# Swap-product add of the S4 stage moved from GpSimd to VectorE through a PSUM buffer, and the low halves of the weight split moved to GpSimd

A Trainium2 kernel in raw Bass, reviewed for correctness before it was run.

## The reference

~~~python
import numpy as np
import jax
import jax.numpy as jnp
def _softmax(x, axis=-1):
    return jax.nn.softmax(x, axis=axis)
def _gelu(x):
    return jax.nn.gelu(x, approximate=True)
def _silu(x):
    return jax.nn.silu(x)
def _sigmoid(x):
    return jax.nn.sigmoid(x)
def _layernorm(x, axis=-1, eps=1e-05):
    m = jnp.mean(x, axis=axis, keepdims=True)
    v = jnp.var(x, axis=axis, keepdims=True)
    return (x - m) / jnp.sqrt(v + eps)
def _scatter_add(tgt, idx, src, axis=0):
    return tgt.at[idx].add(src)
def _segment_sum(src, seg, n):
    return jax.ops.segment_sum(src, seg, n)
kernel_name = 'mk_vit_tower_d1_tok_img4096_r4_5c1ca8'
def setup_inputs(seed: int=0):
    np.random.seed(seed)
    _w = jnp.asarray
    def _rec_inputs():
        import jax
        import jax.numpy as jnp
        _rk = jax.random.key(seed)
        x = -0.0064186 + 0.999588 * jax.random.normal(jax.random.fold_in(_rk, 1), (64, 128, 64, 2), jnp.float32)
        return x
    x = _rec_inputs()
    def _L0_tok_setup():
        import jax, jax.numpy as jnp
        import numpy as np
        import math
        H, N, C, L_VAL = (128, 64, 1, 1024)
        EPS = 1e-07
        def _reciprocal(x, epsilon):
            xc = jnp.conj(x)
            return xc / (x * xc + epsilon)
        key = jax.random.key(seed)
        k1, k2, k3 = jax.random.split(key, 3)
        log_dt = math.log(0.001) + jax.random.uniform(k1, (H,), dtype=jnp.float32) * (math.log(0.1) - math.log(0.001))
        log_dt = jnp.tile(log_dt[:, None], (1, 2))
        lam_im = jax.random.normal(k2, (N,), dtype=jnp.float32)
        Lambda = jnp.stack([-0.5 * jnp.ones((N,), jnp.float32), lam_im], axis=-1)
        W = jax.random.normal(k3, (C, H, N, 2), dtype=jnp.float32)
        return {'log_dt': log_dt, 'Lambda': Lambda, 'W': W, 'L': L_VAL}
    _L0_tok_all = _L0_tok_setup()
    _L0_tok_in = {k: v for k, v in _L0_tok_all.items() if k in ('log_dt', 'Lambda')}
    del _L0_tok_all
    def _L0_attn_setup():
        import jax, jax.numpy as jnp
        import numpy as np
        import math
        B, T, D_IN, D_OUT = (2, 512, 1024, 1024)
        N_HEADS, N_KV = (32, 8)
        HEAD_DIM = D_OUT // N_HEADS
        GROUP_SIZE = N_HEADS // N_KV
        ROPE_BASE = 500000.0
        CTX = 512
        def _rope_tables(head_dim, base, seq_len):
            inv_freq = 1.0 / base ** (jnp.arange(0, head_dim, 2, dtype=jnp.float32) / head_dim)
            t = jnp.arange(seq_len, dtype=jnp.float32)
            freqs = jnp.einsum('i,j->ij', t, inv_freq)
            return (jnp.cos(freqs), jnp.sin(freqs))
        def _apply_rope(x, cos, sin):
            x1, x2 = jnp.split(x, 2, axis=-1)
            c = cos[None, None]
            s = sin[None, None]
            return jnp.concatenate([x1 * c - x2 * s, x1 * s + x2 * c], axis=-1)
        key = jax.random.key(seed)
        ks = jax.random.split(key, 5)
        scale = 0.02
        return {'x': jax.random.normal(ks[0], (B, T, D_IN), dtype=jnp.float32), 'Wq': jax.random.normal(ks[1], (D_IN, D_OUT), dtype=jnp.float32) * scale, 'Wk': jax.random.normal(ks[2], (D_IN, N_KV * HEAD_DIM), dtype=jnp.float32) * scale, 'Wv': jax.random.normal(ks[3], (D_IN, N_KV * HEAD_DIM), dtype=jnp.float32) * scale, 'Wo': jax.random.normal(ks[4], (D_OUT, D_OUT), dtype=jnp.float32) * scale}
    _L0_attn_all = _L0_attn_setup()
    _L0_attn_in = {k: v for k, v in _L0_attn_all.items() if k in ('Wq', 'Wk', 'Wv', 'Wo')}
    del _L0_attn_all
    def _L0_ffn_setup():
        import jax, jax.numpy as jnp
        import numpy as np
        ALPHA = 32
        R = 16
        SCALING = ALPHA / R
        key = jax.random.key(seed)
        k1, k2, k3, k4 = jax.random.split(key, 4)
        B_, S, D = (4, 512, 1024)
        H, r, O = (8, R, 1024)
        x = jax.random.normal(k1, (B_, S, D), dtype=jnp.float32)
        A = jax.random.normal(k2, (H, r, D), dtype=jnp.float32) * 0.02
        Bm = jax.random.normal(k3, (H, O, r), dtype=jnp.float32) * 0.02
        Wr = jax.random.normal(k4, (H, D), dtype=jnp.float32) * 0.02
        br = jnp.zeros((H,), dtype=jnp.float32)
        return {'x': x, 'A': A, 'B': Bm, 'Wr': Wr, 'br': br}
    _L0_ffn_all = _L0_ffn_setup()
    _L0_ffn_in = {k: v for k, v in _L0_ffn_all.items() if k in ('A', 'B', 'Wr', 'br')}
    del _L0_ffn_all
    return {'x': x, 'L0_tok_log_dt': _L0_tok_in['log_dt'], 'L0_tok_Lambda': _L0_tok_in['Lambda'], 'L0_attn_Wq': _L0_attn_in['Wq'], 'L0_attn_Wk': _L0_attn_in['Wk'], 'L0_attn_Wv': _L0_attn_in['Wv'], 'L0_attn_Wo': _L0_attn_in['Wo'], 'L0_ffn_A': _L0_ffn_in['A'], 'L0_ffn_B': _L0_ffn_in['B'], 'L0_ffn_Wr': _L0_ffn_in['Wr'], 'L0_ffn_br': _L0_ffn_in['br']}
def reference(x, L0_tok_log_dt, L0_tok_Lambda, L0_attn_Wq, L0_attn_Wk, L0_attn_Wv, L0_attn_Wo, L0_ffn_A, L0_ffn_B, L0_ffn_Wr, L0_ffn_br):
    import jax
    import jax.numpy as jnp
    def _L0_tok_ref(log_dt, Lambda, W, L):
        import jax, jax.numpy as jnp
        import numpy as np
        import math
        H, N, C, L_VAL = (128, 64, 1, 1024)
        EPS = 1e-07
        def _reciprocal(x, epsilon):
            xc = jnp.conj(x)
            return xc / (x * xc + epsilon)
        Lam = Lambda[:, 0] + 1j * Lambda[:, 1]
        Wc = W[..., 0] + 1j * W[..., 1]
        dt = jnp.exp(log_dt)
        dt_Lambda = dt[:, None, 0] * Lambda[None, :, 0] + 1j * (dt[:, None, 1] * Lambda[None, :, 1])
        pos = jnp.arange(L, dtype=jnp.float32)
        gt0 = (Lam.real > 0).astype(dt_Lambda.real.dtype)
        P_max = jax.lax.stop_gradient(dt_Lambda * (gt0 * (L - 1)))
        dt_Lambda_neg = dt_Lambda * (1 - 2 * gt0)
        num = jnp.exp(dt_Lambda_neg) - 1
        den = jnp.exp(dt_Lambda_neg * L) - 1
        Wc = Wc * num * _reciprocal(den * Lam, EPS)
        P = dt_Lambda[..., None] * pos - P_max[..., None]
        K = jnp.einsum('chn,hnl->chl', Wc, jnp.exp(P))
        return K.real.astype(jnp.float32)
    def _L0_attn_ref(x, Wq, Wk, Wv, Wo):
        import jax, jax.numpy as jnp
        import numpy as np
        import math
        B, T, D_IN, D_OUT = (2, 512, 1024, 1024)
        N_HEADS, N_KV = (32, 8)
        HEAD_DIM = D_OUT // N_HEADS
        GROUP_SIZE = N_HEADS // N_KV
        ROPE_BASE = 500000.0
        CTX = 512
        def _rope_tables(head_dim, base, seq_len):
            inv_freq = 1.0 / base ** (jnp.arange(0, head_dim, 2, dtype=jnp.float32) / head_dim)
            t = jnp.arange(seq_len, dtype=jnp.float32)
            freqs = jnp.einsum('i,j->ij', t, inv_freq)
            return (jnp.cos(freqs), jnp.sin(freqs))
        def _apply_rope(x, cos, sin):
            x1, x2 = jnp.split(x, 2, axis=-1)
            c = cos[None, None]
            s = sin[None, None]
            return jnp.concatenate([x1 * c - x2 * s, x1 * s + x2 * c], axis=-1)
        b, t, _ = x.shape
        cos, sin = _rope_tables(HEAD_DIM, ROPE_BASE, t)
        q = (x @ Wq).reshape(b, t, N_HEADS, HEAD_DIM).transpose(0, 2, 1, 3)
        k = (x @ Wk).reshape(b, t, N_KV, HEAD_DIM).transpose(0, 2, 1, 3)
        v = (x @ Wv).reshape(b, t, N_KV, HEAD_DIM).transpose(0, 2, 1, 3)
        q = _apply_rope(q, cos, sin)
        k = _apply_rope(k, cos, sin)
        k_h = jnp.repeat(k, GROUP_SIZE, axis=1)
        v_h = jnp.repeat(v, GROUP_SIZE, axis=1)
        scores = jnp.einsum('bhqd,bhkd->bhqk', q, k_h) / math.sqrt(HEAD_DIM)
        causal = jnp.triu(jnp.ones((t, t), dtype=bool), k=1)
        scores = jnp.where(causal[None, None], jnp.finfo(scores.dtype).min, scores)
        attn = jax.nn.softmax(scores, axis=-1)
        ctx = jnp.einsum('bhqk,bhkd->bhqd', attn, v_h)
        ctx = ctx.transpose(0, 2, 1, 3).reshape(b, t, D_OUT)
        return ctx @ Wo
    def _L0_ffn_ref(x, A, B, Wr, br):
        import jax, jax.numpy as jnp
        import numpy as np
        ALPHA = 32
        R = 16
        SCALING = ALPHA / R
        H = A.shape[0]
        router_logits = jnp.einsum('bsd,hd->bsh', x, Wr) + br
        scores = H * jax.nn.softmax(router_logits, axis=-1)
        low = jnp.einsum('bsd,hrd->bshr', x, A)
        out = jnp.einsum('bshr,hor,bsh->bso', low, B, scores)
        return SCALING * out
    h = _L0_tok_ref(L0_tok_log_dt, L0_tok_Lambda, x, 1024)
    h = h + _L0_attn_ref(_layernorm(h, axis=-1), L0_attn_Wq, L0_attn_Wk, L0_attn_Wv, L0_attn_Wo)
    h = h + _L0_ffn_ref(_layernorm(h, axis=-1), L0_ffn_A, L0_ffn_B, L0_ffn_Wr, L0_ffn_br)
    return h
_drawn_inputs = setup_inputs
def setup_inputs(seed=0):
    import zlib
    import numpy as np
    out = dict(_drawn_inputs(seed))
    spreads = {'L0_ffn_br': (0.0, 0.1)}
    factors = {}
    for name, (base, spread) in spreads.items():
        noise = np.random.default_rng([zlib.crc32(name.encode()), seed]).standard_normal(out[name].shape)
        drawn = base * np.exp(spread * noise) if base else spread * noise
        out[name] = jnp.asarray(drawn.astype(out[name].dtype))
    for name, factor in factors.items():
        out[name] = (out[name] * factor).astype(out[name].dtype)
    return out
~~~

## The kernel before

This version passed the check below.

Parts that the change does not touch are left out, as marked.

~~~python
from contextlib import ExitStack
import concourse.bass as bass
import numpy as np
from concourse import mybir
f32 = mybir.dt.float32
f16 = mybir.dt.float16
ALU = mybir.AluOpType
ACT = mybir.ActivationFunctionType
AX = mybir.AxisListType
P = 128
NB = 64
T = 128
D = 1024
NS = 64
H, G, HD = 32, 8, 32
HG = H // G
KC = D // P
NF, R = 8, 16
AW = NF * R + NF
WS = 64.0
INV_WS = 1.0 / WS
LN_EPS = 1e-5
RECIP_EPS = 1e-7
HALF = D // 2
RP = 4
FFN_SCALE = 2.0 * NF
ROPE_BASE = 500000.0
TOPS = 4
QROW = D // TOPS
DIG = 16
SEG = 16
NPOS = DIG + SEG
TOP_ORDER = (0, 2, 1, 3)
LENGTHS = 2 + TOPS
TC = 16
CHUNKS = T // TC
WIN = 4
WINDOWS = T // WIN
PER_CHUNK = TC // WIN
XT = 8
ZR = 4
HR = 2
XR = 3
XWR = 4
MAGIC = 12582912.0
INV_2PI = 0.15915494309189535
TWO_PI_HI = 6.28125
TWO_PI_LO = 2.0 * float(np.pi) - 6.28125
PI_SAFE = 3.1415925
C_IDENT, C_MASK = 0, 128
C_QC, C_QS, C_KC, C_KS = 256, 288, 320, 352
C_POS = 384
C_END = C_POS + NPOS
C_LEN = C_END + 2
C_DEL = C_LEN + LENGTHS
C_RE = C_DEL + LENGTHS
C_IM, C_NRE, C_SIGN = C_RE + 1, C_RE + 2, C_RE + 3
C_N = C_RE + 4
def constants():
# ... lines 60 to 72 left out
    c[:, C_LEN:C_LEN + LENGTHS] = [1, D] + [QROW * q for q in TOP_ORDER]
    c[:, C_DEL:C_DEL + LENGTHS] = [0, 0] + [QROW * (TOPS - 1 - 2 * q) for q in TOP_ORDER]
    c[:NS, C_RE] = 1.0
    c[NS:, C_IM] = 1.0
# ... lines 77 to 80 left out
def vit_layer(nc, x, log_dt, lam, wq, wk, wv, wo, aw, bm, br, consts, h0, out):
    with ExitStack() as keep:
        def sbk(name, shape, dt=f32):
            return keep.enter_context(nc.sbuf_tensor(name, shape, dt))
        W = {
            "cst": sbk("cst", [P, C_N]),
            "br_all": sbk("br_all", [P, NF]),
            "wq_hi": sbk("wq_hi", [P, KC, D], f16), "wq_lo": sbk("wq_lo", [P, KC, D], f16),
            "wo_hi": sbk("wo_hi", [P, KC, D], f16), "wo_lo": sbk("wo_lo", [P, KC, D], f16),
            "wkv_hi": sbk("wkv_hi", [P, KC, 512], f16), "wkv_lo": sbk("wkv_lo", [P, KC, 512], f16),
            "aw_hi": sbk("aw_hi", [P, KC, AW], f16), "aw_lo": sbk("aw_lo", [P, KC, AW], f16),
            "bm_hi": sbk("bm_hi", [P, D], f16), "bm_lo": sbk("bm_lo", [P, D], f16),
        }
        s4_stage(nc, x, log_dt, lam, wq, wk, wv, wo, aw, bm, br, consts, h0, W)
        layer_stage(nc, h0, out, W)
V_F, V_X, V_E, V_T = 15, 16, 17, 25
def s4_stage(nc, x, log_dt, lam, wq, wk, wv, wo, aw, bm, br, consts, h0, W):
    with ExitStack() as ctx:
        def sb(name, shape, dt=f32):
            return ctx.enter_context(nc.sbuf_tensor(name, shape, dt))
        def sem(name):
            return ctx.enter_context(nc.semaphore(name))
        def ps(name):
            return ctx.enter_context(nc.psum_tensor(name, [P, 512], f32))
        cst = W["cst"]
        re_row, im_row, neg_re_row, row_sign = (cst[:, c:c + 1] for c in (C_RE, C_IM, C_NRE, C_SIGN))
        z = [sb(f"z{i}", [P, 4, QROW]) for i in range(ZR)]
        xa = [sb(f"xa{i}", [P, XT, NB]) for i in range(XR)]
        xb = [sb(f"xb{i}", [P, XT, NB]) for i in range(XR)]
        xw = [sb(f"xw{i}", [P, WIN, TOPS, NB]) for i in range(XWR)]
        pi = sb("pi", [P, WIN, TOPS, NB])
        expo = sb("expo", [P, T, NPOS])
        theta = sb("theta", [P, TC, NPOS])
        turns = sb("turns", [P, TC, NPOS])
        tab = [sb(f"tab{i}", [P, TC, 2, NPOS]) for i in range(2)]
        hout = [sb(f"hout{i}", [P, 2, HALF]) for i in range(HR)]
        wst = [sb(f"wst{i}", [P, KC * AW]) for i in range(2)]
        top_r = sb("top_r", [P, TOPS, T])
        lam_p = sb("lam_p", [P, 2])
        gt0 = sb("gt0", [P, 1])
        sgn = sb("sgn", [P, 1])
        off = sb("off", [P, 2])
        length = sb("length", [P, LENGTHS])
        pos = sb("pos", [P, NPOS])
        zr = sb("zr", [P, T])
        zi = sb("zi", [P, T])
        rr = sb("rr", [P, T])
        ss = sb("ss", [P, T])
        b0, b1, b2, b3 = (z[i][:, :, :].rearrange("p s l -> p (s l)") for i in range(4))
        b4 = pi[:, :, :, :].rearrange("p t q c -> p (t q c)")
        b5, b6 = (hout[i][:, :, :].rearrange("p t l -> p (t l)") for i in range(2))
        b7 = tab[1][:, :, :, :].rearrange("p t s n -> p (t s n)")
        b8 = xw[3][:, :, :, :].rearrange("p t q c -> p (t q c)")
        def part(buf, at, n):
            return buf[:, at:at + n]
        def rows(buf, at, n):
            return buf[:, at:at + n * T].rearrange("p (a t) -> p a t", a=n)
        ldt, dt, tau, dden = part(b0, 0, 2 * T), part(b0, 2 * T, 2 * T), rows(b0, 4 * T, 2), rows(b0, 6 * T, 2)
        yi, t2 = rows(b1, 0, LENGTHS), rows(b1, 6 * T, 2)
        pk, em = rows(b2, 0, LENGTHS), rows(b2, 6 * T, 2)
        pf, nd_r = rows(b3, 0, LENGTHS), rows(b3, 6 * T, 2)
        t0, t1, dr, di, gr, gi, q0, q1 = (part(b4, T * i, T) for i in range(8))
        xr, nd_i = rows(b5, 0, LENGTHS), rows(b5, 6 * T, 2)
        sy = rows(b6, 0, LENGTHS)
        hy = rows(b7, 0, LENGTHS)
        mag = rows(b8, 0, TOPS)
        half, dm1, dm2 = turns, theta, turns
        hps = [ps(f"hps{i}") for i in range(4)]
        u = [ps(f"u{i}") for i in range(2)]
        top_i = ps("top_i")
        u4 = [a[:, :].rearrange("p (t s n) -> p t s n", t=TC, s=2) for a in u]
        top_i3 = top_i[:, :].rearrange("p (t q) -> p t q", q=TOPS)
        small_in = sem("small_in")
        pre_v = sem("pre_v")
        pre_a = sem("pre_a")
        x_in = [sem(f"x_in{i}") for i in range(XR)]
        w_in = [sem(f"w_in{i}") for i in range(2)]
        w_hi = sem("w_hi")
        w_lo = sem("w_lo")
        tab_v = sem("tab_v")
        tab_a = sem("tab_a")
        pr_done = sem("pr_done")
        pi_done = sem("pi_done")
        xw_done = sem("xw_done")
        z_made = sem("z_made")
        z_sum = sem("z_sum")
# ... lines 167 to 169 left out
        TV, TA = 13, 3
        SUM_AT = (1, 3)
# ... lines 172 to 175 left out
        PIECES = []
        for k in range(CHUNKS):
            PIECES += [(4 * k + 1, "wq", k, D, 1), (4 * k + 1, "wo", k, D, 1), (4 * k + 2, "wkv", k, 512, 2)]
            if k < 2:
                PIECES.append((4 * k + 3, ("aw", "bm")[k], None, (KC * AW, D)[k], 1))
        SRC = {"wq": (wq,), "wo": (wo,), "wkv": (wk, wv), "aw": (aw,), "bm": (bm,)}
        def loads_until(n):
            return 16 * sum(PIECES[i][4] for i in range(n % 2, n + 1, 2))
        def weight(name, k):
            t = W[name]
            if k is not None:
                return t[:, k, :]
            return t[:, :, :].rearrange("p k n -> p (k n)") if name.startswith("aw") else t[:, :]
        with nc.Block() as block:
            @block.sync
            def _(sp):
                def load_x(q):
                    slot, toks = q % XR, slice(XT * q, XT * q + XT)
                    if q >= XR:
                        sp.wait_ge(pr_done, 2 * (q - XR) + 2)
                        sp.wait_ge(pi_done, 2 * (q - XR) + 2)
                    sp.dma_start(xa[slot][:, :, :],
                                 x[:, :, toks, :].rearrange("r n t c -> (r n) t c")).then_inc(x_in[slot], 16)
                    for r in range(2):
                        sp.dma_start(xb[slot][r * NS:r * NS + NS, :, :], x[1 - r, :, toks, :]).then_inc(x_in[slot], 16)
                def load_weight(n):
                    _, name, k, width, _ = PIECES[n]
                    if n >= 2:
                        sp.wait_ge(w_lo, n - 1)
                    at = 0
                    for src in SRC[name]:
                        piece = src if k is None else src[k * P:k * P + P, :]
                        sp.dma_start(wst[n % 2][:, at:at + piece.shape[1]], piece).then_inc(w_in[n % 2], 16)
                        at += piece.shape[1]
                def store(g):
                    sp.wait_ge(h_copied, 2 * g + 2)
                    for j in range(2):
                        sp.dma_start(h0[:, 2 * g:2 * g + 2, HALF * j:HALF * j + HALF],
                                     hout[g % HR][NB * j:NB * j + NB, :, :]).then_inc(h_sent[g % HR], 16)
                sp.dma_start(ldt, log_dt.rearrange("t r -> (t r)").partition_broadcast(P)).then_inc(small_in, 16)
                for r in range(2):
# ... lines 217 to 223 left out
                sent = 2
                for w in range(WINDOWS):
                    if w % 2 == 0 and w // 2 + 2 < T // XT:
                        load_x(w // 2 + 2)
                    store(2 * w)
                    while sent < len(PIECES) and PIECES[sent - 2][0] <= w:
                        load_weight(sent)
                        sent += 1
                    store(2 * w + 1)
                for i in range(HR):
                    sp.wait_ge(h_sent[i], 32 * (T // 2 // HR))
            @block.gpsimd
            def _(pool):
                def add(w):
                    pool.wait_ge(pr_done, w + 1)
                    pool.wait_ge(pi_done, w + 1)
                    xw_w = xw[w % XWR]
                    nc.gpsimd.tensor_tensor(xw_w[:, :, :, :], xw_w[:, :, :, :], pi[:, :, :, :],
                                            ALU.add).then_inc(xw_done, 1)
                for w in range(WINDOWS):
                    add(w)
            @block.scalar
            def _(act):
                A = nc.scalar
                def sines(k):
                    act.wait_ge(tab_v, TV * k + 6)
                    A.activation(half[:, :, :], theta[:, :, :], ACT.Sin, scale=0.5).then_inc(tab_a, 1)
                    act.wait_ge(tab_a, TA * k + 1)
                    A.activation(theta[:, :, :], theta[:, :, :], ACT.Sin).then_inc(tab_a, 1)
                    A.activation(half[:, :, :], half[:, :, :], ACT.Square).then_inc(tab_a, 1)
                def products(w, e):
                    q, slot = w // 2, w // 2 % XR
                    if e == 0:
                        act.wait_ge(x_in[slot], 48 * (q // XR + 1))
                        if w >= XWR:
                            act.wait_ge(tok_done, WIN * (w - XWR) + WIN)
                    t = WIN * w + e
                    for c in range(TOPS):
                        last = A.activation(xw[w % XWR][:, e, c, :], xa[slot][:, t % XT, :], ACT.Copy,
                                            scale=top_r[:, c, t:t + 1])
                    if e == WIN - 1:
                        last.then_inc(pr_done, 1)
                def evict(t):
                    g = t // 2
                    act.wait_ge(tok_done, t + 1)
                    if t % 2 == 0 and g >= HR:
                        act.wait_ge(h_sent[g % HR], 32 * (g // HR))
                    A.activation(hout[g % HR][:, t % 2, :], hps[t % 4][:, :], ACT.Copy).then_inc(h_copied, 1)
                def weight_hi(n):
                    _, name, k, width, _ = PIECES[n]
                    act.wait_ge(w_in[n % 2], loads_until(n))
                    A.activation(weight(name + "_hi", k), wst[n % 2][:, 0:width], ACT.Copy, scale=WS).then_inc(w_hi, 1)
                act.wait_ge(small_in, 80)
                A.activation(dt, ldt, ACT.Exp).then_inc(pre_a, 1)
                act.wait_ge(pre_v, V_F)
                A.activation(sy, pf, ACT.Sin).then_inc(pre_a, 1)
                A.activation(hy, pf, ACT.Sin, scale=0.5).then_inc(pre_a, 1)
                sines(0)
                act.wait_ge(pre_v, V_X)
                A.activation(tau, xr[:, 0:2, :], ACT.Tanh, scale=0.5).then_inc(pre_a, 1)
                A.activation(mag, xr[:, 2:LENGTHS, :], ACT.Exp).then_inc(pre_a, 1)
                act.wait_ge(pre_v, V_E)
                for toks in (slice(0, TC), slice(TC, T)):
                    A.activation(expo[:, toks, :], expo[:, toks, :], ACT.Exp).then_inc(pre_a, 1)
                act.wait_ge(pre_v, V_T)
                for w in range(2):
                    for e in range(WIN):
                        products(w, e)
                for w in range(WINDOWS):
                    k = w // PER_CHUNK
                    if w % PER_CHUNK == 1 and k + 1 < CHUNKS:
                        sines(k + 1)
                    if w % PER_CHUNK in (0, 1, 2):
                        for n, p in enumerate(PIECES):
                            if p[1] == ("wq", "wo", "wkv")[w % PER_CHUNK] and p[2] == k:
                                weight_hi(n)
                    elif k < 2:
                        weight_hi(4 * k + 3)
                    for e in range(WIN):
                        if w + 2 < WINDOWS:
                            products(w + 2, e)
                        evict(WIN * w + e)
            @block.vector
            def _(dve):
                V = nc.vector
# ... lines 309 to 314 left out
                def across(row, k, *shape):
                    a = row[:, k * TC:k * TC + TC].unsqueeze(2)
                    return a.broadcast_to([P, TC, shape[0]]) if len(shape) == 1 else \
                        a.unsqueeze(3).broadcast_to([P, TC, *shape])
                def angles(k):
                    V.tensor_tensor(theta[:, :, :], across(zi, k, NPOS),
                                    pos[:, :].unsqueeze(1).broadcast_to([P, TC, NPOS]), ALU.mult).then_inc(tab_v, 1)
                    dve.wait_ge(tab_v, TV * k + 1)
                    V.tensor_scalar(turns[:, :, :], theta[:, :, :], INV_2PI, MAGIC, ALU.mult, ALU.add).then_inc(tab_v, 1)
                    dve.wait_ge(tab_v, TV * k + 2)
                    V.tensor_scalar(turns[:, :, :], turns[:, :, :], MAGIC, None, ALU.subtract).then_inc(tab_v, 1)
                    dve.wait_ge(tab_v, TV * k + 3)
                    V.scalar_tensor_tensor(theta[:, :, :], turns[:, :, :], -TWO_PI_HI, theta[:, :, :],
# ... lines 328 to 334 left out
                def tables(k):
                    at, toks = tab[k % 2], slice(k * TC, k * TC + TC)
                    dve.wait_ge(tab_a, TA * k + 3)
                    dve.wait_ge(pre_a, 7 if k else 6)
                    V.tensor_scalar(half[:, :, :], half[:, :, :], -2.0, 1.0, ALU.mult, ALU.add).then_inc(tab_v, 1)
                    V.tensor_tensor(at[:, :, 1, :], expo[:, toks, :], theta[:, :, :], ALU.mult).then_inc(tab_v, 1)
                    dve.wait_ge(tab_v, TV * k + 7)
                    V.tensor_tensor(at[:, :, 0, :], expo[:, toks, :], half[:, :, :], ALU.mult).then_inc(tab_v, 1)
                def digits(k):
                    at = tab[k % 2][:, :, :, 0:DIG]
                    m1, m2 = (a[:, :, :].rearrange("p t (s n) -> p t s n", s=2) for a in (dm1, dm2))
                    dve.wait_ge(tab_v, TV * k + 9)
                    V.tensor_tensor(m1, across(rr, k, 2, DIG), at, ALU.mult).then_inc(tab_v, 1)
                    V.tensor_tensor(m2, across(ss, k, 2, DIG), at, ALU.mult).then_inc(tab_v, 1)
                    dve.wait_ge(tab_v, TV * k + 11)
                    V.tensor_tensor(u4[k % 2][:, :, 0, :], m1[:, :, 0, :], m2[:, :, 1, :], ALU.add).then_inc(tab_v, 1)
                    V.tensor_tensor(u4[k % 2][:, :, 1, :], m2[:, :, 0, :], m1[:, :, 1, :],
                                    ALU.subtract).then_inc(tab_v, 1)
                def swapped(w):
                    q, slot = w // 2, w // 2 % XR
                    dve.wait_ge(x_in[slot], 48 * (q // XR + 1))
                    if w >= 1:
                        dve.wait_ge(xw_done, w)
                    t = WIN * w
                    V.tensor_tensor(pi[:, :, :, :],
                                    xb[slot][:, t % XT:t % XT + WIN, :].unsqueeze(2).broadcast_to([P, WIN, TOPS, NB]),
                                    top_i3[:, t:t + WIN, :].unsqueeze(3).broadcast_to([P, WIN, TOPS, NB]),
                                    ALU.mult).then_inc(pi_done, 1)
                def table_z(g):
                    k, at = g // (TC // 2), g % (TC // 2)
                    if g >= ZR:
                        dve.wait_ge(tok_done, 2 * (g - ZR) + 2)
                    if at == 0:
                        dve.wait_ge(tab_v, TV * k + 13)
                    digit = u[k % 2][:, :].rearrange("p (s n) -> p s n", n=DIG)[:, 4 * at:4 * at + 4, :]
                    step_ = tab[k % 2][:, 2 * at:2 * at + 2, :, DIG:].rearrange("p t s n -> p (t s) n")
                    V.tensor_tensor(z[g % ZR][:, :, :].rearrange("p s (a b) -> p s a b", a=DIG),
                                    digit.unsqueeze(3).broadcast_to([P, 4, DIG, SEG]),
                                    step_.unsqueeze(2).broadcast_to([P, 4, DIG, SEG]), ALU.mult).then_inc(z_made, 1)
                def sum_z(g):
                    zg = z[g % ZR][:, :, :].rearrange("p (t s) l -> p t s l", s=2)
                    dve.wait_ge(z_made, g + 1)
                    V.tensor_tensor(zg[:, :, 0, :], zg[:, :, 0, :], zg[:, :, 1, :], ALU.add).then_inc(z_sum, 1)
                def weight_lo(n):
                    _, name, k, width, _ = PIECES[n]
                    dve.wait_ge(w_hi, n + 1)
                    V.scalar_tensor_tensor(weight(name + "_lo", k), wst[n % 2][:, 0:width], WS,
                                           weight(name + "_hi", k), ALU.mult, ALU.subtract).then_inc(w_lo, 1)
                dve.wait_ge(small_in, 80)
                step(V.tensor_scalar(gt0[:, :], lam_p[:, 0:1], 0.0, None, ALU.is_gt))
                step(V.tensor_scalar(off[:, :], cst[:, C_END:C_END + 2], gt0[:, :], None, ALU.mult),
                     V.tensor_scalar(sgn[:, :], gt0[:, :], -2.0, 1.0, ALU.mult, ALU.add),
                     V.scalar_tensor_tensor(length[:, :], cst[:, C_DEL:C_DEL + LENGTHS], gt0[:, :],
                                            cst[:, C_LEN:C_LEN + LENGTHS], ALU.mult, ALU.add))
                step(V.tensor_scalar(length[:, :], length[:, :], sgn[:, :], None, ALU.mult),
                     *[V.tensor_scalar(pos[:, at:at + n], cst[:, C_POS + at:C_POS + at + n],
                                       off[:, d:d + 1], None, ALU.add) for d, n, at in ((0, DIG, 0), (1, SEG, DIG))])
                dve.wait_ge(pre_a, 1)
                dt_v = dt.rearrange("p (t r) -> p t r", r=2)
                step(V.tensor_scalar(zr[:, :], dt_v[:, :, 0], lam_p[:, 0:1], None, ALU.mult),
                     V.tensor_scalar(zi[:, :], dt_v[:, :, 1], lam_p[:, 1:2], None, ALU.mult))
                def lengthened(row):
                    return (row[:, :].unsqueeze(1).broadcast_to([P, LENGTHS, T]),
                            length[:, :].unsqueeze(2).broadcast_to([P, LENGTHS, T]))
                step(V.tensor_tensor(yi, *lengthened(zi), ALU.mult))
                step(V.tensor_scalar(pk, yi, INV_2PI, MAGIC, ALU.mult, ALU.add))
                step(V.tensor_scalar(pk, pk, MAGIC, None, ALU.subtract))
                step(V.scalar_tensor_tensor(pf, pk, -TWO_PI_HI, yi, ALU.mult, ALU.add))
                step(V.scalar_tensor_tensor(pf, pk, -TWO_PI_LO, pf, ALU.mult, ALU.add))
# ... lines 404 to 407 left out
                assert steps[0] == V_X
                step(V.tensor_tensor(expo[:, :, :], zr[:, :].unsqueeze(2).broadcast_to([P, T, NPOS]),
                                     pos[:, :].unsqueeze(1).broadcast_to([P, T, NPOS]), ALU.mult))
                assert steps[0] == V_E
                dve.wait_ge(pre_a, 5)
                step(V.tensor_scalar(dden, tau, -1.0, 1.0, ALU.mult, ALU.add),
                     V.tensor_tensor(hy, hy, hy, ALU.mult))
                step(V.reciprocal(dden, dden),
                     V.tensor_scalar(t2, hy[:, 0:2, :], -2.0, 1.0, ALU.mult, ALU.add),
                     V.tensor_scalar(top_r[:, :, :], hy[:, 2:LENGTHS, :], -2.0, 1.0, ALU.mult, ALU.add),
                     V.scalar_tensor_tensor(top_i3.rearrange("p t q -> p q t"), sy[:, 2:LENGTHS, :], row_sign, mag,
                                            ALU.mult, ALU.mult))
                step(V.scalar_tensor_tensor(em, tau, 2.0, dden, ALU.mult, ALU.mult),
# ... lines 421 to 424 left out
                step(V.scalar_tensor_tensor(nd_r, hy[:, 0:2, :], -2.0, t2, ALU.mult, ALU.add),
                     V.tensor_scalar(t0, nd_i[:, 1, :], lam_p[:, 1:2], None, ALU.mult),
                     V.tensor_scalar(t1, nd_i[:, 1, :], lam_p[:, 0:1], None, ALU.mult))
                step(V.scalar_tensor_tensor(dr, nd_r[:, 1, :], lam_p[:, 0:1], t0, ALU.mult, ALU.subtract),
                     V.scalar_tensor_tensor(di, nd_r[:, 1, :], lam_p[:, 1:2], t1, ALU.mult, ALU.add))
                step(V.tensor_tensor(q0, dr, dr, ALU.mult),
# ... lines 431 to 435 left out
                step(V.reciprocal(q0, q0),
                     V.tensor_tensor(t0, nd_i[:, 0, :], dr, ALU.mult),
                     V.tensor_tensor(t1, nd_r[:, 0, :], di, ALU.mult))
                step(V.tensor_tensor(gr, gr, q0, ALU.mult),
                     V.tensor_tensor(gi, t0, t1, ALU.subtract))
                step(V.tensor_tensor(gi, gi, q0, ALU.mult),
                     V.tensor_scalar(t1, gr, im_row, None, ALU.mult))
                step(V.tensor_scalar(t0, gi, im_row, None, ALU.mult),
                     V.scalar_tensor_tensor(ss[:, :], gi, neg_re_row, t1, ALU.mult, ALU.subtract))
                step(V.scalar_tensor_tensor(rr[:, :], gr, re_row, t0, ALU.mult, ALU.subtract))
                tables(0)
                digits(0)
                swapped(0)
                for w in range(WINDOWS):
                    k, at = w // PER_CHUNK, w % PER_CHUNK
                    if w + 1 < WINDOWS:
                        swapped(w + 1)
                    table_z(2 * w)
                    table_z(2 * w + 1)
                    if at in SUM_AT:
                        sum_z(2 * w + 1)
                    for n, piece in enumerate(PIECES):
                        if piece[0] == w:
                            weight_lo(n)
                    if k + 1 < CHUNKS:
                        if at == 0:
                            angles(k + 1)
                        if at == 2:
                            tables(k + 1)
                        if at == 3:
                            digits(k + 1)
            @block.tensor
            def _(pe):
                for w in range(WINDOWS):
                    pe.wait_ge(xw_done, w + 1)
                    for g in (2 * w, 2 * w + 1):
                        pe.wait_ge(z_made, g + 1)
                        if summed(g):
                            pe.wait_ge(z_sum, sums_before(g) + 1)
                        parts = 1 if summed(g) else 2
                        for t in (2 * g, 2 * g + 1):
                            if t >= 4:
                                pe.wait_ge(h_copied, t - 3)
                            for i in range(2):
                                for m in range(parts):
                                    last = pe.matmul(hps[t % 4][:, QROW * i:QROW * i + QROW],
                                                     xw[w % XWR][:, t % WIN, 2 * i:2 * i + 2, :],
                                                     z[g % ZR][:, 2 * (t % 2) + m, :],
                                                     start=(m == 0), stop=(m == parts - 1))
                            last.then_inc(tok_done, 1)
def layer_stage(nc, h0, out, W):
    with ExitStack() as ctx:
        def sb(name, shape, dt=f32):
            return ctx.enter_context(nc.sbuf_tensor(name, shape, dt))
        def sem(name):
            return ctx.enter_context(nc.semaphore(name))
        def ps(name):
            return ctx.enter_context(nc.psum_tensor(name, [P, 512], f32))
# ... lines 494 to 499 left out
        xs = [sb(f"xs{i}", [P, 2, D], f16) for i in range(2)]
        xt = [sb(f"xt{i}", [P, 2 * KC, P], f16) for i in range(2)]
        x2t = sb("x2t", [P, 2 * KC, P], f16)
        bn = [sb(f"bn{i}", [P, 12]) for i in range(2)]
        mv = [sb(f"mv{i}", [P, 2]) for i in range(2)]
# ... lines 505 to 533 left out
        h2 = sb("h2", [P, D])
        s_ps = [ps(f"s_ps{i}") for i in range(2)]
        pv_ps, pa, pb, pc, pd, tx = (ps(n) for n in ("pv_ps", "pa", "pb", "pc", "pd", "tx"))
        ln_in = sem("ln_in")
# ... lines 538 to 599 left out
        with nc.Block() as block:
            @block.sync
            def _(sp):
# ... lines 603 to 677 left out
                bodies(sp, body)
                sp.wait_ge(out_sent, 16 * NB)
            @block.tensor
            def _(pe):
# ... lines 682 to 747 left out
                def low(b):
# ... lines 749 to 751 left out
                    reached(pe, x2t_in, 16, b, 16)
                    products(pd[:, 0:AW], x2t, "aw", slice(0, AW), 0, KC).then_inc(low_done, 1)
                def ls_transpose(b):
                    if not has(b):
# ... lines 756 to 816 left out
            def _(act):
                A = nc.scalar
# ... lines 819 to 827 left out
                def p_high(b, g):
# ... lines 829 to 832 left out
                    landed(act, pb_, pg)
                    A.activation(p16[g % 2][:, 0:HG * P], pr[g % 2][:, :], ACT.Copy).then_inc(ph_done, 1)
                def ctx_high(b, g, odd):
                    if not has(b):
                        return
                    reached(act, pv_done, G, b, g + 1)
                    if g == 0:
                        reached(act, wo_done, 2, b - 2, 2)
                    A.activation(ctx_t[odd][:, g, :], pv_ps[:, 0:P], ACT.Copy).then_inc(ctxh_done, 1)
                def norm_root(w, b):
                    if not has(b):
# ... lines 844 to 846 left out
                    reached(act, ln_y[w], 2, b, 1)
                    A.activation(nrm[w][:, 2:3], nrm[w][:, 1:2], ACT.Exp, scale=-0.5).then_inc(ln_y[w], 1)
                def norm_apply(w, b, odd):
                    if not has(b):
# ... lines 851 to 855 left out
                    A.activation(dst[:, :], src[:, :], ACT.Identity, bias=nrm[w][:, 6:7],
                                 scale=nrm[w][:, 5:6]).then_inc(ln_x[w], 1)
                def x_high(w, b):
                    if not has(b):
                        return
                    reached(act, ln_x[w], 1, b, 1)
                    reached(act, (xt_in, x2t_in)[w], 16, b)
                    A.activation(xs[w][:, 0, :], (h_ln, xn)[w][:, :], ACT.Copy).then_inc(xh_done[w], 1)
                def q_high_a(b):
                    if not has(b):
# ... lines 866 to 868 left out
                    A.activation(qs[:, 0:16, 0, 0, :], qr[:, :].rearrange("p (h d) -> p h d", d=HD),
                                 ACT.Copy).then_inc(qh_done, 1)
                def q_high_b(b):
                    if not has(b):
# ... lines 873 to 875 left out
                    A.activation(qs[:, 16:32, 0, 0, :], qr[:, :].rearrange("p (h d) -> p h d", d=HD),
                                 ACT.Copy).then_inc(qh_done, 1)
                def k_high(b):
                    if not has(b):
# ... lines 880 to 883 left out
                    A.activation(ks[:, :, 0, 0, :], kr[:, :].rearrange("p (h d) -> p h d", d=HD),
                                 ACT.Copy).then_inc(kh_done, 1)
                def v_high(b, odd):
                    if not has(b):
                        return
                    reached(act, kv_used, 1, b, 1)
                    reached(act, pv_done, G, b - 1)
                    A.activation(v_hi[odd][:, :], vf[:, :], ACT.Copy).then_inc(vh_done, 1)
                def router_exp(b):
                    if not has(b):
# ... lines 894 to 897 left out
                def ls_high(b):
# ... lines 899 to 901 left out
                    reached(act, out_done, 2, b)
                    A.activation(ls_hi[:, :], tx[:, 0:P], ACT.Copy).then_inc(lsh_done, 1)
                def body(i, odd):
                    q_high_b(i)
# ... lines 906 to 943 left out
            def _(dve):
                V = nc.vector
# ... lines 946 to 961 left out
                def ctx_low(b, g, odd):
# ... lines 963 to 965 left out
                    V.tensor_tensor(ctx_t[odd][:, G + g, :], pv_ps[:, 0:P], ctx_t[odd][:, g, :],
                                    ALU.subtract).then_inc(ctxl_done, 1)
                def norm_half(w, src, b, half):
                    V.bn_stats(bn[w][:, 6 * half:6 * half + 6], src[:, 512 * half:512 * half + 512]).then_inc(ln_v[w], 1)
# ... lines 970 to 974 left out
                def norm_refine(w, b):
# ... lines 976 to 982 left out
                    reached(dve, ln_v[w], 8, b, 6)
                    V.tensor_tensor(scale, y, c, ALU.mult).then_inc(ln_v[w], 1)
                    reached(dve, ln_v[w], 8, b, 7)
                    V.scalar_tensor_tensor(shift, mv[w][:, 0:1], -1.0, scale, ALU.mult, ALU.mult).then_inc(ln_v[w], 1)
                def norm1_stats(b):
                    if not has(b):
# ... lines 989 to 993 left out
                def x_low(w, b, half):
# ... lines 995 to 998 left out
                    V.tensor_tensor(xs[w][:, 1, cols], (h_ln, xn)[w][:, cols], xs[w][:, 0, cols],
                                    ALU.subtract).then_inc(xl_done[w], 1)
                def rotate(cos_part, sin_part, src, n, at_c, at_s):
                    x4 = src.rearrange("p (h a d) -> p h a d", h=n, a=2)
# ... lines 1003 to 1068 left out
                def router_weights(b):
# ... lines 1070 to 1076 left out
                    V.tensor_tensor(ls[:, :].rearrange("p (h r) -> p h r", r=R),
                                    pd[:, 0:P].rearrange("p (h r) -> p h r", r=R),
                                    w8[:, :].unsqueeze(2).broadcast_to([P, NF, R]), ALU.mult).then_inc(low_v, 1)
                def ls_low(b):
                    if not has(b):
                        return
                    reached(dve, lsh_done, 1, b, 1)
                    V.tensor_tensor(ls_lo[:, :], tx[:, 0:P], ls_hi[:, :], ALU.subtract).then_inc(lsl_done, 1)
                def body(i, odd):
                    q_rotate(i, 1)
# ... lines 1087 to 1130 left out
            @block.gpsimd
            def _(pool):
                def normalise(b, g):
                    if not has(b):
# ... lines 1135 to 1139 left out
                def p_low(b, g):
# ... lines 1141 to 1144 left out
                    nc.gpsimd.tensor_tensor(p[:, HG * P:], pr[g % 2][:, :], p[:, 0:HG * P],
                                            ALU.subtract).then_inc(pl_done, 1)
                def sum_q(b, half):
                    if not has(b):
# ... lines 1149 to 1152 left out
                    reached(pool, ql_done, 2, pb_, ph + 1)
                    nc.gpsimd.tensor_tensor(qr[:, :], rt_c[:, :], rt_s[:, :], ALU.add).then_inc(q_sum, 1)
                def q_low(b, half):
                    if not has(b):
# ... lines 1157 to 1159 left out
                    nc.gpsimd.tensor_tensor(part[:, :, 1, :], qr[:, :].rearrange("p (h d) -> p h d", d=HD),
                                            part[:, :, 0, :], ALU.subtract).then_inc(ql_done, 1)
                def sum_k(b):
                    if not has(b):
# ... lines 1164 to 1166 left out
                    reached(pool, kl_done, 1, b)
                    nc.gpsimd.tensor_tensor(kr[:, :], kt_c[:, :], kt_s[:, :], ALU.add).then_inc(k_sum, 1)
                def k_low(b):
                    if not has(b):
                        return
                    reached(pool, kh_done, 1, b, 1)
                    nc.gpsimd.tensor_tensor(ks[:, :, 1, 0, :], kr[:, :].rearrange("p (h d) -> p h d", d=HD),
                                            ks[:, :, 0, 0, :], ALU.subtract).then_inc(kl_done, 1)
                def v_low(b, odd):
                    if not has(b):
                        return
                    reached(pool, vh_done, 1, b, 1)
                    nc.gpsimd.tensor_tensor(v_lo[odd][:, :], vf[:, :], v_hi[odd][:, :], ALU.subtract).then_inc(vl_done, 1)
                def body(i, odd):
                    normalise(i - 1, 7)
# ... lines 1182 to 1204 left out
_INS = ['x', 'log_dt', 'lam', 'wq', 'wk', 'wv', 'wo', 'aw', 'bm', 'br', 'consts']
# ... lines 1206 to 1216 left out
def kernel(**inputs):
# ... lines 1218 to 1222 left out
    for name in _INS:
        arrays[name] = np.ascontiguousarray(laid[name])
        args.append(nc.dram_tensor(name, arrays[name].shape, f32, kind="ExternalInput").ap())
    h0 = nc.dram_tensor("h0", (NB, T, D), f32).ap()
    out = nc.dram_tensor("out", (NB, T, D), f32, kind="ExternalOutput").ap()
# ... lines 1228 to 1231 left out
~~~

## The change

The version rebalances the S4 stage between VectorE and GpSimd. The swapped product `pi` now lives in the one free PSUM bank, two tokens at a time, and VectorE adds it into `xw` itself, so TensorE's operand no longer passes through GpSimd. GpSimd takes over the f16 low parts of the weights, subtracting each high part from a 64-times-scaled fp32 copy that ScalarE writes to `scaled`. The setup scratch that used to share `pi` gets its own tensor, `rows4`.

~~~diff
--- before.py
+++ after.py
@@ -107,9 +107,10 @@
         z = [sb(f"z{i}", [P, 4, QROW]) for i in range(ZR)]
         xa = [sb(f"xa{i}", [P, XT, NB]) for i in range(XR)]
         xb = [sb(f"xb{i}", [P, XT, NB]) for i in range(XR)]
         xw = [sb(f"xw{i}", [P, WIN, TOPS, NB]) for i in range(XWR)]
-        pi = sb("pi", [P, WIN, TOPS, NB])
+        rows4 = sb("rows4", [P, 8 * T])
+        scaled = sb("scaled", [P, KC * AW])
         expo = sb("expo", [P, T, NPOS])
         theta = sb("theta", [P, TC, NPOS])
         turns = sb("turns", [P, TC, NPOS])
         tab = [sb(f"tab{i}", [P, TC, 2, NPOS]) for i in range(2)]
@@ -126,9 +127,9 @@
         zi = sb("zi", [P, T])
         rr = sb("rr", [P, T])
         ss = sb("ss", [P, T])
         b0, b1, b2, b3 = (z[i][:, :, :].rearrange("p s l -> p (s l)") for i in range(4))
-        b4 = pi[:, :, :, :].rearrange("p t q c -> p (t q c)")
+        b4 = rows4[:, :]
         b5, b6 = (hout[i][:, :, :].rearrange("p t l -> p (t l)") for i in range(2))
         b7 = tab[1][:, :, :, :].rearrange("p t s n -> p (t s n)")
         b8 = xw[3][:, :, :, :].rearrange("p t q c -> p (t q c)")
         def part(buf, at, n):
@@ -147,8 +148,9 @@
         half, dm1, dm2 = turns, theta, turns
         hps = [ps(f"hps{i}") for i in range(4)]
         u = [ps(f"u{i}") for i in range(2)]
         top_i = ps("top_i")
+        pi = ps("pi")[:, :].rearrange("p (t q c) -> p t q c", t=2, q=TOPS)
         u4 = [a[:, :].rearrange("p (t s n) -> p t s n", t=TC, s=2) for a in u]
         top_i3 = top_i[:, :].rearrange("p (t q) -> p t q", q=TOPS)
         small_in = sem("small_in")
         pre_v = sem("pre_v")
@@ -192,9 +194,9 @@
                 def load_x(q):
                     slot, toks = q % XR, slice(XT * q, XT * q + XT)
                     if q >= XR:
                         sp.wait_ge(pr_done, 2 * (q - XR) + 2)
-                        sp.wait_ge(pi_done, 2 * (q - XR) + 2)
+                        sp.wait_ge(pi_done, 4 * (q - XR) + 4)
                     sp.dma_start(xa[slot][:, :, :],
                                  x[:, :, toks, :].rearrange("r n t c -> (r n) t c")).then_inc(x_in[slot], 16)
                     for r in range(2):
                         sp.dma_start(xb[slot][r * NS:r * NS + NS, :, :], x[1 - r, :, toks, :]).then_inc(x_in[slot], 16)
@@ -233,16 +235,12 @@
                 for i in range(HR):
                     sp.wait_ge(h_sent[i], 32 * (T // 2 // HR))
             @block.gpsimd
             def _(pool):
-                def add(w):
-                    pool.wait_ge(pr_done, w + 1)
-                    pool.wait_ge(pi_done, w + 1)
-                    xw_w = xw[w % XWR]
-                    nc.gpsimd.tensor_tensor(xw_w[:, :, :, :], xw_w[:, :, :, :], pi[:, :, :, :],
-                                            ALU.add).then_inc(xw_done, 1)
-                for w in range(WINDOWS):
-                    add(w)
+                for n, (_, name, k, width, _) in enumerate(PIECES):
+                    pool.wait_ge(w_hi, n + 1)
+                    nc.gpsimd.tensor_tensor(weight(name + "_lo", k), scaled[:, 0:width],
+                                            weight(name + "_hi", k), ALU.subtract).then_inc(w_lo, 1)
             @block.scalar
             def _(act):
                 A = nc.scalar
                 def sines(k):
@@ -271,9 +269,12 @@
                     A.activation(hout[g % HR][:, t % 2, :], hps[t % 4][:, :], ACT.Copy).then_inc(h_copied, 1)
                 def weight_hi(n):
                     _, name, k, width, _ = PIECES[n]
                     act.wait_ge(w_in[n % 2], loads_until(n))
-                    A.activation(weight(name + "_hi", k), wst[n % 2][:, 0:width], ACT.Copy, scale=WS).then_inc(w_hi, 1)
+                    if n >= 1:
+                        act.wait_ge(w_lo, n)
+                    A.activation(weight(name + "_hi", k), wst[n % 2][:, 0:width], ACT.Copy, scale=WS)
+                    A.activation(scaled[:, 0:width], wst[n % 2][:, 0:width], ACT.Copy, scale=WS).then_inc(w_hi, 1)
                 act.wait_ge(small_in, 80)
                 A.activation(dt, ldt, ACT.Exp).then_inc(pre_a, 1)
                 act.wait_ge(pre_v, V_F)
                 A.activation(sy, pf, ACT.Sin).then_inc(pre_a, 1)
@@ -349,18 +350,21 @@
                     dve.wait_ge(tab_v, TV * k + 11)
                     V.tensor_tensor(u4[k % 2][:, :, 0, :], m1[:, :, 0, :], m2[:, :, 1, :], ALU.add).then_inc(tab_v, 1)
                     V.tensor_tensor(u4[k % 2][:, :, 1, :], m2[:, :, 0, :], m1[:, :, 1, :],
                                     ALU.subtract).then_inc(tab_v, 1)
-                def swapped(w):
+                def swapped(w, e):
                     q, slot = w // 2, w // 2 % XR
                     dve.wait_ge(x_in[slot], 48 * (q // XR + 1))
-                    if w >= 1:
-                        dve.wait_ge(xw_done, w)
-                    t = WIN * w
-                    V.tensor_tensor(pi[:, :, :, :],
-                                    xb[slot][:, t % XT:t % XT + WIN, :].unsqueeze(2).broadcast_to([P, WIN, TOPS, NB]),
-                                    top_i3[:, t:t + WIN, :].unsqueeze(3).broadcast_to([P, WIN, TOPS, NB]),
+                    t = WIN * w + 2 * e
+                    V.tensor_tensor(pi,
+                                    xb[slot][:, t % XT:t % XT + 2, :].unsqueeze(2).broadcast_to([P, 2, TOPS, NB]),
+                                    top_i3[:, t:t + 2, :].unsqueeze(3).broadcast_to([P, 2, TOPS, NB]),
                                     ALU.mult).then_inc(pi_done, 1)
+                def add(w, e):
+                    at = xw[w % XWR][:, 2 * e:2 * e + 2, :, :]
+                    dve.wait_ge(pr_done, w + 1)
+                    dve.wait_ge(pi_done, 2 * w + e + 1)
+                    V.tensor_tensor(at, pi, at, ALU.add).then_inc(xw_done, 1)
                 def table_z(g):
                     k, at = g // (TC // 2), g % (TC // 2)
                     if g >= ZR:
                         dve.wait_ge(tok_done, 2 * (g - ZR) + 2)
@@ -374,13 +378,8 @@
                 def sum_z(g):
                     zg = z[g % ZR][:, :, :].rearrange("p (t s) l -> p t s l", s=2)
                     dve.wait_ge(z_made, g + 1)
                     V.tensor_tensor(zg[:, :, 0, :], zg[:, :, 0, :], zg[:, :, 1, :], ALU.add).then_inc(z_sum, 1)
-                def weight_lo(n):
-                    _, name, k, width, _ = PIECES[n]
-                    dve.wait_ge(w_hi, n + 1)
-                    V.scalar_tensor_tensor(weight(name + "_lo", k), wst[n % 2][:, 0:width], WS,
-                                           weight(name + "_hi", k), ALU.mult, ALU.subtract).then_inc(w_lo, 1)
                 dve.wait_ge(small_in, 80)
                 step(V.tensor_scalar(gt0[:, :], lam_p[:, 0:1], 0.0, None, ALU.is_gt))
                 step(V.tensor_scalar(off[:, :], cst[:, C_END:C_END + 2], gt0[:, :], None, ALU.mult),
                      V.tensor_scalar(sgn[:, :], gt0[:, :], -2.0, 1.0, ALU.mult, ALU.add),
@@ -444,20 +443,20 @@
                      V.scalar_tensor_tensor(ss[:, :], gi, neg_re_row, t1, ALU.mult, ALU.subtract))
                 step(V.scalar_tensor_tensor(rr[:, :], gr, re_row, t0, ALU.mult, ALU.subtract))
                 tables(0)
                 digits(0)
-                swapped(0)
+                for e in range(2):
+                    swapped(0, e)
+                    add(0, e)
                 for w in range(WINDOWS):
                     k, at = w // PER_CHUNK, w % PER_CHUNK
-                    if w + 1 < WINDOWS:
-                        swapped(w + 1)
-                    table_z(2 * w)
-                    table_z(2 * w + 1)
+                    for e in range(2):
+                        if w + 1 < WINDOWS:
+                            swapped(w + 1, e)
+                            add(w + 1, e)
+                        table_z(2 * w + e)
                     if at in SUM_AT:
                         sum_z(2 * w + 1)
-                    for n, piece in enumerate(PIECES):
-                        if piece[0] == w:
-                            weight_lo(n)
                     if k + 1 < CHUNKS:
                         if at == 0:
                             angles(k + 1)
                         if at == 2:
@@ -466,9 +465,9 @@
                             digits(k + 1)
             @block.tensor
             def _(pe):
                 for w in range(WINDOWS):
-                    pe.wait_ge(xw_done, w + 1)
+                    pe.wait_ge(xw_done, 2 * w + 2)
                     for g in (2 * w, 2 * w + 1):
                         pe.wait_ge(z_made, g + 1)
                         if summed(g):
                             pe.wait_ge(z_sum, sums_before(g) + 1)
~~~

## The check

The check is the build for the chip, then a run in the instruction-level simulator with its race detector on. The run must end, and the outputs must be finite and agree with the reference within bounds. The ways it can end:

A. it passes
B. a data race: two accesses to the same memory (SBUF, PSUM or DRAM) that nothing orders, a PSUM bank conflict among them
C. a semaphore race: a wait that different increments can meet, or an increment or clear that is not ordered with a wait and can change what the wait sees
D. deadlock or hang: instructions wait on each other for ever, whether the build finds the cycle, the simulator stops, or the run times out
E. NaN or inf turns up in an output or on the way
F. wrong values: finite, but they differ from the reference by more than the check allows
G. a read of memory that was never written or still holds another tile's data, or an access out of bounds
H. the build refuses the kernel: no space, an operand or instruction that the hardware rules do not allow, or a check of the builder such as low-precision accumulation
I. the chip stops the program with an error

## The review, before the run

**Space.** PSUM holds `hps` 4, `u` 2, `top_i` 1 and `pi` 1, which is exactly eight banks. `pi` is 2·4·64 = 512 fp32, one bank. In SBUF the persistent weights take about 92.1 KB per partition. The S4 buffers take about 103.3 KB, including the new `scaled` (8·136·4 = 4352 B). The total of about 195.5 KB fits the roughly 208 KiB usable.

**Operand rules.** `swapped` has one PSUM input (`top_i3`) and an fp32 PSUM output. `add` has one PSUM and one SBUF input. GpSimd touches only SBUF. All shapes are `[P, 2, 4, 64]`, and `t % XT` is 0, 2, 4 or 6, so no slice leaves `xb`.

**Weight split.** ScalarE writes hi and then `scaled`, with `w_hi` only on the second. In-order completion covers the first, as `products` already relies on with its single `last.then_inc(pr_done, 1)`. GpSimd waits `w_hi >= n + 1`. ScalarE waits `w_lo >= n` before reusing `scaled`. SP's `w_lo >= n - 1` still frees `wst`, because `w_lo` follows both ScalarE reads. ScalarE visits pieces 0 to 25 in `PIECES` order. Scaling by 64 is exact, so the values do not change.

**`xw`.** `add` waits `pr_done >= w + 1`. ScalarE's refill waits on `tok_done`. TensorE waits `xw_done >= 2 * w + 2`, against two increments per window.

**`xb`.** `pi_done` now counts four per eight-token load, and SP waits `4 * (q - XR) + 4`. This matches.

**Deadlock.** VectorE trip w needs `products(w + 1)`, which ScalarE finishes in its trip w−1 after evicting three tokens of window w−1. Those tokens need only `add`, `table_z` and `sum_z` from VectorE trips up to w−1. GpSimd waits only on `w_hi`. No cycle appears.

**`rows4`.** It holds eight rows of 128, all that the setup scratch `t0`…`q1` uses.

**`pi`, the least trusted place.** It is now a single buffer, written by `swapped` and read by `add` on the same engine. The read after the write is ordered by `dve.wait_ge(pi_done, 2 * w + e + 1)`. The next write is another matter. The old `dve.wait_ge(xw_done, w)` in `swapped` is gone, and no VectorE wait on `xw_done` remains.

Take the setup: `add(0, 0)` reads `pi`, then `swapped(0, 1)` overwrites it after waiting only on `x_in[slot]`, already met by `swapped(0, 0)`. In the loop, `add(w + 1, 0)`, `table_z(2 * w)` and `swapped(w + 1, 1)` follow each other. The `tok_done` wait in `table_z` concerns window w−2, and its `tab_v` wait concerns work issued before the add. Neither covers the add.

Between e = 1 and the next window the gap is often closed by accident, through `sum_z` waiting on `z_made` or the `tab_v` waits in `angles` and `tables`. The pair inside a window is never closed.

Queue order probably makes this overwrite harmless on an in-order datapath; the Trainium skill's VectorE page measures only the read-after-write as unsafe. The rest of the kernel does not rely on queue order, however. `sum_q` waits on GpSimd's own `ql_done` before rewriting `qr`, `sum_k` does the same with `kl_done`, and `sines` waits on `tab_a` before overwriting `theta`, which the previous ScalarE instruction reads. In the visible code, same-engine overwrites of a buffer just read are separated by a completion. A detector that orders accesses only through semaphores would report `add` reading `pi` against the following `swapped` writing it. The open question is whether it exempts this case.

**Numerics.** The product and sum are the same fp32 operations as before, so no drift is expected.

Chances: A 0.38, B 0.52, C 0.02, D 0.03, E 0.01, F 0.01, G 0.01, H 0.02, I 0.00.

Forecast: B

## The result

The version failed with a data race.

~~~text
RaceCondition: Single-core race (core 0)
WRITE(pi) without proper synchronization with prior op READ(pi) which is DVE instruction #63, but this WRITE is only synchronized with DVE instructions through #62.
Prior Instruction I-1589 : DVE TensorTensor wait:S[pi_done]>=1 out=[dt.float32@xw0_set:[[1024, 128], [1, 512]]] in=[dt.float32@pi_set:[[512, 128], [1, 512]], dt.float32@xw0_set:[[1024, 128], [1, 512]]] op=AluOpType.add  update:S[xw_done]++1
Current Instruction I-1591 : DVE TensorTensor wait:S[x_in0]>=48 out=[dt.float32@pi_set:[[512, 128], [1, 512]]] in=[dt.float32@xb0_set+128:[[512, 128], [64, 2], [0, 4], [1, 64]], dt.float32@top_i_set+8:[[512, 128], [1, 8], [0, 64]]] op=AluOpType.mult  update:S[pi_done]++1
~~~

## The repair

A later version passed the same check. Against the failing version:

~~~diff
--- before.py
+++ after.py
@@ -348,18 +348,20 @@
                     V.tensor_tensor(m1, across(rr, k, 2, DIG), at, ALU.mult).then_inc(tab_v, 1)
                     V.tensor_tensor(m2, across(ss, k, 2, DIG), at, ALU.mult).then_inc(tab_v, 1)
                     dve.wait_ge(tab_v, TV * k + 11)
                     V.tensor_tensor(u4[k % 2][:, :, 0, :], m1[:, :, 0, :], m2[:, :, 1, :], ALU.add).then_inc(tab_v, 1)
                     V.tensor_tensor(u4[k % 2][:, :, 1, :], m2[:, :, 0, :], m1[:, :, 1, :],
                                     ALU.subtract).then_inc(tab_v, 1)
                 def swapped(w, e):
                     q, slot = w // 2, w // 2 % XR
                     dve.wait_ge(x_in[slot], 48 * (q // XR + 1))
+                    if w + e > 0:
+                        dve.wait_ge(xw_done, 2 * w + e)
                     t = WIN * w + 2 * e
                     V.tensor_tensor(pi,
                                     xb[slot][:, t % XT:t % XT + 2, :].unsqueeze(2).broadcast_to([P, 2, TOPS, NB]),
                                     top_i3[:, t:t + 2, :].unsqueeze(3).broadcast_to([P, 2, TOPS, NB]),
                                     ALU.mult).then_inc(pi_done, 1)
                 def add(w, e):
                     at = xw[w % XWR][:, 2 * e:2 * e + 2, :, :]
                     dve.wait_ge(pr_done, w + 1)
                     dve.wait_ge(pi_done, 2 * w + e + 1)
@@ -446,20 +448,21 @@
                 digits(0)
                 for e in range(2):
                     swapped(0, e)
                     add(0, e)
                 for w in range(WINDOWS):
                     k, at = w // PER_CHUNK, w % PER_CHUNK
                     for e in range(2):
                         if w + 1 < WINDOWS:
                             swapped(w + 1, e)
+                        table_z(2 * w + e)
+                        if w + 1 < WINDOWS:
                             add(w + 1, e)
-                        table_z(2 * w + e)
                     if at in SUM_AT:
                         sum_z(2 * w + 1)
                     if k + 1 < CHUNKS:
                         if at == 0:
                             angles(k + 1)
                         if at == 2:
                             tables(k + 1)
                         if at == 3:
                             digits(k + 1)
~~~

## Which parts matter

Each of these was run through the same check:

- only the part of the repair at lines 357 to 357 (from `t = WIN * w + 2 * e`) of the failing version: passed the check
- only the part of the repair at lines 455 to 456 (from `add(w + 1, e)`) of the failing version: failed with a data race, as before

## Why

**The fault.** The change moved the add that reads `pi` onto VectorE, where `swapped` already wrote it, and removed the wait between the read and the next write. Before it, `swapped` contained `if w >= 1:` and `dve.wait_ge(xw_done, w)`. That wait held the overwrite of `pi` until the GpSimd add had finished reading it. In the failing version `swapped(w, e)` waits only on `x_in[slot]`, while `pi` is still a single buffer. The detector does not accept VectorE's program order as an ordering between the read and the next write.

**The trip in the message.** The prior instruction waits on `S[pi_done]>=1` and writes `xw0_set` with no offset. `2 * w + e + 1` equals 1 only for w = 0 and e = 0, so it is `add(0, 0)`. The current instruction reads `xb0_set+128` and `top_i_set+8`. With `t = WIN * w + 2 * e` = 2, the `xb` offset is 2·64 = 128 and the `top_i` offset is 2·4 = 8, so it is `swapped(0, 1)`. These two follow each other in the setup loop `for e in range(2):`.

The sequence is:
1. `swapped(0, 0)` writes `pi` and raises `pi_done` to 1.
2. `add(0, 0)` waits for that, reads `pi`, and will raise `xw_done` when it completes. The tool calls it DVE instruction #63.
3. `swapped(0, 1)` waits on `x_in0 >= 48`, which `swapped(0, 0)` had already required. It then writes `pi`.

The last completion VectorE has observed on this path is the one that met `pi_done >= 1`, which is that of `swapped(0, 0)`. This fits the tool's "through #62", one short of the read. Nothing between steps 2 and 3 waits on `xw_done`, the only semaphore that `add(0, 0)` increments.

**The repair.** The lines that remove the fault are `if w + e > 0:` and `dve.wait_ge(xw_done, 2 * w + e)` in `swapped`. The adds run in the order (0,0), (0,1), (1,0) and so on, each incrementing `xw_done` once, and no other instruction increments it. Exactly 2w + e adds precede `swapped(w, e)`, so the threshold is met only when the last reader of `pi` has completed.

The wait covers all 63 overwrites of the 64 calls, up to 2·31 + 1 = 63. It cannot block for ever on its own account, because the adds it counts stand earlier in the same queue. It therefore cures the missing order and does not merely hide the message. The run with only this part passed the check.

**The other part.** Placing `table_z(2 * w + e)` between `swapped` and `add` does not remove the race. Alone it failed with a data race as before. It leaves the setup loop untouched, and in the main loop `add(w + 1, 0)` is then followed directly by `swapped(w + 1, 1)`. Its likely use is to put work between the product and the add that waits for it; no timing is shown.

**Not settled.** The report names only the first pair. Which later pairs would also have been reported is not shown, although the added wait orders all of them.

## On a chip

Nothing shown settles whether the chip would compute wrong values here. The Trainium skill's page "VectorE: DVE Perf Modes" measures a same-engine read-after-write without a semaphore as unsafe but reports no measurement of a write after a read. The skill also gives VectorE a strict first-in, first-out queue, so an early overwrite looks unlikely, yet no page promises that it cannot happen.

## The review in hindsight

The review was right, and the deciding step was following the removed wait: "The old `dve.wait_ge(xw_done, w)` in `swapped` is gone, and no VectorE wait on `xw_done` remains." It then named the exact pair that the tool reported: "`add(0, 0)` reads `pi`, then `swapped(0, 1)` overwrites it after waiting only on `x_in[slot]`". It also checked that the waits in `table_z` do not cover the add.

It left open whether the detector exempts a write after a read on one engine. It used the kernel's own habit as evidence, such as `sines` waiting on `tab_a` before overwriting `theta`, and put B ahead of A on that basis. The run settles the question: the case is not exempt.

Its other findings, on the weight split, the `xb` counts and deadlock, are consistent with the run in which the added wait alone passed the check.

## What to carry to other kernels

When a buffer's consumer moves onto its producer's engine, keep an ordering for both directions: the read after the write, and the next write after that read. For two compute instructions on VectorE this check does not accept queue order for the second direction, so have the writer wait for the read to complete, for example on the reader's completion semaphore. For each removed wait, find the reuse it protected. Where the reader alone increments that semaphore, count its increments that precede each new write to get the threshold.
